# A change to a kernel

A Trainium2 kernel in Tile for eight cores. Each change is traced through the code before it is run; then its result is given, and at the end why.

## The inputs

From the reference program:

~~~python
kernel_name = 'mk_conv_seq_d1_conv_nchw256_40551f'
~~~

The reference program's inputs, by name, type and shape, before any split over the cores:

~~~text
x: bfloat16 [16, 256, 96, 96]
L0_conv_prototypes: bfloat16 [1, 16, 256]
L0_conv_pos_embed: bfloat16 [1, 256, 64, 64]
L0_conv_q_w: bfloat16 [256, 256]
L0_conv_q_b: bfloat16 [256]
L0_conv_k_w: bfloat16 [256, 256]
L0_conv_k_b: bfloat16 [256]
L0_conv_v_w: bfloat16 [256, 256]
L0_conv_v_b: bfloat16 [256]
L0_conv_out_w: bfloat16 [256, 256]
L0_conv_out_b: bfloat16 [256]
L0_conv_dw_w: bfloat16 [256, 1, 3, 3]
L0_conv_bn_g: bfloat16 [256]
L0_conv_bn_b: bfloat16 [256]
L0_conv_bn_mean: bfloat16 [256]
L0_conv_bn_var: bfloat16 [256]
L0_conv_gn_g: bfloat16 [256]
L0_conv_gn_b: bfloat16 [256]
~~~

## The kernel

This version passes the check below.

~~~python
import numpy as np
import ml_dtypes
import concourse.bass as bass
from concourse import mybir
from concourse.expressions_rust import smax, smin
from concourse.libnrt import PhysicalAddress
from concourse.replica_groups import get_dma_mask_from_physical, logical_to_physical_core_id
BF = mybir.dt.bfloat16
F32 = mybir.dt.float32
ACT = mybir.ActivationFunctionType
ALU = mybir.AluOpType
AX = mybir.AxisListType
ET = mybir.EngineType
NCORES = 8
B, C, H, W, P = 16, 256, 96, 96, 16
HW = H * W
AB = [1, 2, 3, 4, 5, 6, 7, 8, 0]
NA = len(AB)
SR = H // NCORES
SP_ = SR * W
NSL = 4
UQ = HW // 2
DEPTH = 3
EPS = 1e-5
SCALE = C ** -0.5
def input_shard_spec():
    return {}
def _consts():
    ident = np.eye(128, dtype=np.float32)
    s0 = np.zeros((128, 98), np.float32)
    s1 = np.zeros((128, 98), np.float32)
    for w in range(96):
        s0[w, w + 1] = 1
        s1[w, w] = 1
    u6 = np.zeros((128, 96), np.float32)
    for w in range(96):
        k, r = divmod(w, 3)
        for j, v in {0: ((2 * k - 1, 1), (2 * k, 5)), 1: ((2 * k, 3), (2 * k + 1, 3)),
                     2: ((2 * k + 1, 5), (2 * k + 2, 1))}[r]:
            u6[min(max(j, 0), 63), w] += v
    e = np.zeros((128, 2, 256), np.float32)
    mo = np.zeros((128, 2), np.float32)
    for j in range(2):
        for r in range(4):
            dy = r - j
            for p in range(P):
                if 0 <= dy <= 2:
                    e[dy * 3 + 0, j, r * 16 + p] = 1
                    e[dy * 3 + 1, j, 64 + r * 16 + p] = 1
                    e[dy * 3 + 2, j, 128 + r * 16 + p] = 1
                if dy == 1:
                    mo[64 + r * 16 + p, j] = 1
    cb = np.concatenate([ident, s0, s1, u6, e.reshape(128, 512)], axis=1).astype(ml_dtypes.bfloat16)
    blk = np.kron(np.eye(4, dtype=np.float32), np.ones((32, 32), np.float32)) / (32.0 * HW)
    cf = np.concatenate([blk, mo], axis=1).astype(np.float32)
    m = np.ones((8, 14), np.float32)
    m[0, 0] = 0
    m[7, 13] = 0
    return cb, cf, m
def kernel(tc, ins, outs):
    nc = tc.nc
    out = outs[0]
    x = ins["x"]
    I = {k[len("L0_conv_"):]: v for k, v in ins.items() if k.startswith("L0_conv_")}
    cbn, cfn, mn = _consts()
    cb_d = nc.inline_tensor(cbn, name="cst_b")
    cf_d = nc.inline_tensor(cfn, name="cst_f")
    m_d = nc.inline_tensor(mn, name="cst_m")
    from contextlib import ExitStack
    with ExitStack() as es:
        sb = es.enter_context(tc.sbuf_pool(name="sb", bufs=1))
        wk = es.enter_context(tc.sbuf_pool(name="wk", bufs=2))
        pcv = es.enter_context(tc.psum_pool(name="pcv", bufs=2))
        py = es.enter_context(tc.psum_pool(name="py", bufs=1))
        pm = es.enter_context(tc.psum_pool(name="pm", bufs=2))
        slots = [sb.tile([128, HW], BF, name=f"slot{k}") for k in range(NSL)]
        xB = sb.tile([128, 2, HW], BF, name="xB")
        xA = [sb.tile([128, 2, 14, W], BF, name=f"xA{b}") for b in range(NA)]
        stx = [sb.tile([128, 16], F32, name=f"stx{b}") for b in range(NA)]
        rst = [sb.tile([128, 8, 16], F32, name=f"rst{b}") for b in range(NA)]
        PLA = sb.tile([96, 15, 16], BF, name="PLA")
        PLB = sb.tile([96, 8, SR * 16], BF, name="PLB")
        cb = sb.tile([128, cbn.shape[1]], BF, name="cb")
        cf = sb.tile([128, cfn.shape[1]], F32, name="cf")
        mA = sb.tile([96, 14], F32, name="mA")
        prot = sb.tile([16, C], BF, name="prot")
        imB = sb.tile([128, 48, 98], BF, name="imB")
        scratch, off = imB[:].rearrange("p a b -> p (a b)"), [0]
        def carve(*shape):
            n = int(np.prod(shape))
            v = scratch[:, off[0]:off[0] + n]
            off[0] += n + n % 2
            if len(shape) == 2:
                return v.rearrange("p (a b) -> p a b", b=shape[1])
            return v.rearrange("p (a b c) -> p a b c", b=shape[1], c=shape[2])
        kw, qw, vw, ow = carve(2, C), carve(2, C), carve(2, C), carve(2, C)
        posA = carve(2, 10, 64)
        Msb, owT = carve(2, C), carve(2, C)
        dwr = sb.tile([128, 2, 9], BF, name="dwr")
        obr = sb.tile([1, C], BF, name="obr")
        names = ["k_b", "q_b", "v_b", "bn_g", "bn_b", "bn_mean", "bn_var", "gn_g", "gn_b"]
        vc = sb.tile([128, len(names), 2], BF, name="vc")
        ident, S0, S1, U6 = cb[:, 0:128], cb[0:96, 128:226], cb[0:96, 226:324], cb[0:64, 324:420]
        E = [cb[0:9, 420 + 256 * j:676 + 256 * j] for j in range(2)]
        blk, mo = cf[:, 0:128], [cf[:, 128 + j:129 + j] for j in range(2)]
        xr = x.rearrange("b (h p) r w -> b p h r w", p=128)
        xrow = x.rearrange("b c r w -> (b c r) w")
        posr = I["pos_embed"].rearrange("o (h p) i j -> (o p) h i j", p=128)
        w2 = lambda n: I[n].rearrange("(h p) e -> p h e", p=128)
        v2 = lambda n: I[n].rearrange("(h p) -> p h", p=128)
        nc.sync.dma_start(out=kw, in_=w2("k_w"))
        nc.scalar.dma_start(out=qw, in_=w2("q_w"))
        nc.scalar.dma_start(out=cb[:], in_=cb_d[:, :])
        nc.scalar.dma_start(out=ow, in_=w2("out_w"))
        pida = nc.scalar.partition_id()
        nc.sync.dma_start(out=prot[:], in_=I["prototypes"][0])
        pid = nc.sync.partition_id()
        nc.sync.dma_start(out=posA[:, :, 1:9, :], in_=posr[:, :, bass.ds(pid * 8, 8), :])
        nc.scalar.dma_start(out=posA[:, :, 0:1, :], in_=posr[:, :, bass.ds(smax(pida * 8 - 1, 0), 1), :])
        nc.scalar.dma_start(out=posA[:, :, 9:10, :], in_=posr[:, :, bass.ds(smin(pida * 8 + 8, 63), 1), :])
        nc.scalar.dma_start(out=vw, in_=w2("v_w"))
        def load_strip(b):
            if AB[b]:
                src = xrow[bass.ds(pid * SR + (AB[b] * C * H - 1), C * H), :].rearrange("(h p r) w -> p h r w", p=128, r=H)
                nc.sync.dma_start(out=xA[b][:], in_=src[:, :, 0:14, :])
            else:
                top = smax(pid * SR - 1, 0)
                bot = smin(pid * SR + SR, H - 1)
                nc.sync.dma_start(out=xA[b][:, :, 1:13, :], in_=xr[0][:, :, bass.ds(pid * SR, SR), :])
                nc.sync.dma_start(out=xA[b][:, :, 0:1, :], in_=xr[0][:, :, bass.ds(top, 1), :])
                nc.sync.dma_start(out=xA[b][:, :, 13:14, :], in_=xr[0][:, :, bass.ds(bot, 1), :])
        load_strip(0)
        nc.sync.dma_start(out=mA[:], in_=m_d[bass.ds(pid, 1), :].broadcast_to([96, 14]))
        with nc.allow_non_contiguous_dma("vectors"):
            order = ["k_b", "q_b", "v_b", "out_b", "dw_w", "bn_var", "bn_g", "bn_mean", "bn_b", "gn_g", "gn_b"]
            for n in order:
                if n == "out_b":
                    nc.gpsimd.dma_start(out=obr[:], in_=I["out_b"].rearrange("(o c) -> o c", o=1))
                elif n == "dw_w":
                    nc.gpsimd.dma_start(out=dwr[:], in_=I["dw_w"].rearrange("(h p) o a b -> p h (o a b)", p=128))
                else:
                    nc.gpsimd.dma_start(out=vc[:, names.index(n), :], in_=v2(n))
        nc.sync.dma_start(out=cf[:], in_=cf_d[:, :])
        for b in range(1, NA):
            load_strip(b)
        mhalf = sb.tile([128, 2], F32, name="mhalf")
        nc.vector.memset(mhalf[:], -0.5)
        ENG = {ET.PE, ET.DVE, ET.Activation, ET.Pool}
        es.enter_context(tc.manual_schedule(engines=ENG))
        ones = sb.tile([1, 128], BF, name="ones")
        zw = sb.tile([128, 2, 384], BF, name="zw")
        e0 = sb.tile([1, 2], F32, name="e0")
        nc.vector.memset(zw[:], 0.0)
        nc.vector.memset(ones[:], 1.0)
        nc.vector.memset(e0[:], 0.0)
        for b in range(NA):
            nc.vector.memset(stx[b][:], 0.0)
        nc.scalar.activation(out=e0[:], in_=e0[:], func=ACT.Exp)
        warm = py.tile([128, 2, 512], F32, name="yp")
        def busy(n):
            for k in range(n):
                nc.tensor.matmul(warm[:, k % 2, :], lhsT=zw[:, 0, 0:128], rhs=zw[:].rearrange("p a b -> p (a b)")[:, 0:512], start=True, stop=True)
        kb_bc = sb.tile([128, 2, 16], BF, name="kb_bc")
        vb_bc = sb.tile([128, 2, 128], BF, name="vb_bc")
        protT = sb.tile([128, 2, 16], BF, name="protT")
        protR = sb.tile([128, 2, 8, 16], BF, name="protR")
        AT = sb.tile([128, 2, 16], BF, name="AT")
        Mq = sb.tile([128, 2], BF, name="Mq")
        a0 = sb.tile([1, 16], BF, name="a0")
        M2 = sb.tile([128, 2, C], BF, name="M2")
        vf = sb.tile([128, len(names), 2], F32, name="vf")
        inv = sb.tile([128, 2], F32, name="inv")
        beta = sb.tile([128, 2], F32, name="beta")
        dws = sb.tile([128, 2, 9], BF, name="dws")
        dwT = sb.tile([9, C], BF, name="dwT")
        VR = sb.tile([128, C], F32, name="VR")
        GA = sb.tile([64, 160], BF, name="GA")
        t6 = sb.tile([96, 5, 2, 16], F32, name="t6")
        t3 = sb.tile([96, 4, 16], F32, name="t3")
        busy(7)
        t = pm.tile([128, 2, 16], BF, name="pm")
        for h in range(2):
            nc.tensor.transpose(t[:, h, :], prot[:, h * 128:(h + 1) * 128], ident[0:16, 0:16])
        nc.vector.tensor_copy(out=protT[:], in_=t[:])
        nc.vector.tensor_copy(out=kb_bc[:], in_=vc[:, 0, :].unsqueeze(2).broadcast_to([128, 2, 16]))
        tM = pcv.tile([128, 2, 512], F32, name="cv")
        for h in range(2):
            for d in range(2):
                nc.tensor.matmul(tM[:, h, 0:C], lhsT=kw[:, d, h * 128:(h + 1) * 128], rhs=qw[:, d, :], start=d == 0, stop=d == 1)
        for h in range(2):
            nc.vector.tensor_copy(out=Msb[:, h, :], in_=tM[:, h, 0:C])
        to = pcv.tile([128, 4, 512], BF, name="cv")
        for d in range(2):
            for c in range(2):
                nc.tensor.transpose(to[:, 2 * d, c * 128:(c + 1) * 128], ow[:, c, d * 128:(d + 1) * 128], ident)
        nc.scalar.copy(out=owT, in_=to[:].rearrange("p (d z) q -> p d z q", z=2)[:, :, 0, 0:C])
        busy(3)
        ta = pm.tile([128, 2, 16], F32, name="pm")
        for h in range(2):
            for d in range(2):
                nc.tensor.matmul(ta[:, h, :], lhsT=qw[:, d, h * 128:(h + 1) * 128], rhs=kb_bc[:, d, :], start=not (h or d), stop=False)
        for h in range(2):
            for d in range(2):
                nc.tensor.matmul(ta[:, h, :], lhsT=Msb[:, d, h * 128:(h + 1) * 128], rhs=protT[:, d, :], start=False, stop=bool(h and d))
        nc.vector.tensor_scalar(out=AT[:], in0=ta[:], scalar1=SCALE, scalar2=None, op0=ALU.mult)
        tq = pm.tile([128, 2], F32, name="pm")
        for h in range(2):
            for d in range(2):
                nc.tensor.matmul(tq[:, h:h + 1], lhsT=kw[:, d, h * 128:(h + 1) * 128], rhs=vc[:, 1, d:d + 1], start=d == 0, stop=d == 1)
        nc.scalar.copy(out=Mq[:], in_=tq[:])
        t2 = pcv.tile([128, 2, 512], F32, name="cv")
        for h in range(2):
            for d in range(2):
                nc.tensor.matmul(t2[:, h, 0:C], lhsT=vw[:, d, h * 128:(h + 1) * 128], rhs=owT[:, d, :], start=d == 0, stop=d == 1)
        nc.scalar.copy(out=M2[:], in_=t2[:, :, 0:C])
        tg = pm.tile([64, 10, 16], F32, name="pm")
        for i in range(10):
            for h in range(2):
                nc.tensor.matmul(tg[:, i, :], lhsT=posA[:, h, i, :], rhs=AT[:, h, :], start=not (i or h), stop=False)
        ta = pm.tile([1, 16], F32, name="pm")
        for d in range(2):
            nc.tensor.matmul(ta[:], lhsT=vc[:, 1, d:d + 1], rhs=kb_bc[:, d, :], start=d == 0, stop=False)
        for d in range(2):
            nc.tensor.matmul(ta[:], lhsT=Mq[:, d:d + 1], rhs=protT[:, d, :], start=False, stop=d == 1)
        nc.vector.tensor_scalar(out=a0[:], in0=ta[:], scalar1=SCALE, scalar2=None, op0=ALU.mult)
        def logit_rows(lg, rows, first=False):
            for k, (i, b, r) in enumerate(rows):
                for h in range(2):
                    nc.tensor.matmul(lg[:, i, :], lhsT=xA[b][:, h, r, :], rhs=AT[:, h, :], start=first and not (k or h), stop=False)
        def add_position(lg, n):
            for k in range(n):
                nc.tensor.matmul(lg[:, 14 * k:14 * k + 14, :].rearrange("p r q -> p (r q)"), lhsT=ident[0:96, 0:96],
                                 rhs=PLA[:, 0:14, :].rearrange("p r q -> p (r q)"), start=False, stop=k == n - 1)
        nc.tensor.matmul(tg[:], lhsT=ones[:, 0:64], rhs=a0[:].unsqueeze(1).broadcast_to([1, 10, 16]), start=False, stop=True)
        nc.vector.tensor_copy(out=GA[:], in_=tg[:].rearrange("p i q -> p (i q)"))
        nc.vector.tensor_copy(out=vb_bc[:], in_=vc[:, 2, :].unsqueeze(2).broadcast_to([128, 2, 128]))
        nc.vector.tensor_copy(out=protR[:], in_=protT[:].unsqueeze(2).broadcast_to([128, 2, 8, 16]))
        lg0 = pm.tile([96, 14, 16], F32, name="pm")
        logit_rows(lg0, [(r, 0, r) for r in range(7)], True)
        t = pm.tile([96, 160], F32, name="pm")
        nc.tensor.matmul(t[:], lhsT=U6, rhs=GA[:], start=True, stop=True)
        logit_rows(lg0, [(r, 0, r) for r in range(7, 14)])
        nc.vector.tensor_scalar(out=t6[:].rearrange("p a b q -> p (a b q)"), in0=t[:], scalar1=1.0 / 36, scalar2=None, op0=ALU.mult)
        plv = PLA[:].rearrange("p (k r) q -> p k r q", r=3)
        nc.vector.tensor_scalar(out=t3[:], in0=t6[:, 1:5, 0, :], scalar1=3.0, scalar2=None, op0=ALU.mult)
        nc.vector.scalar_tensor_tensor(out=plv[:, :, 0, :], in0=t6[:, :, 0, :], scalar=5.0, in1=t6[:, :, 1, :], op0=ALU.mult, op1=ALU.add)
        nc.vector.scalar_tensor_tensor(out=plv[:, :, 1, :], in0=t6[:, :, 1, :], scalar=5.0, in1=t6[:, :, 0, :], op0=ALU.mult, op1=ALU.add)
        nc.vector.scalar_tensor_tensor(out=plv[:, 0:4, 2, :], in0=t6[:, 0:4, 1, :], scalar=3.0, in1=t3[:], op0=ALU.mult, op1=ALU.add)
        def soft1(lg, n):
            L = wk.tile([96, 28, 16], F32, name="L")
            s = wk.tile([96, 28], F32, name="s")
            nc.vector.tensor_reduce(out=s[:, 0:n], in_=lg[:, 0:n], axis=AX.X, op=ALU.max)
            nc.vector.tensor_tensor(out=L[:, 0:n], in0=lg[:, 0:n], in1=s[:, 0:n].unsqueeze(2).broadcast_to([96, n, 16]), op=ALU.subtract)
            nc.scalar.activation(out=L[:, 0:n], in_=L[:, 0:n], func=ACT.Exp)
            return L
        def soft2(L, n, attn_out, mask=None):
            r_ = wk.tile([96, 28], F32, name="rr")
            nc.vector.tensor_reduce(out=r_[:, 0:n], in_=L[:, 0:n], axis=AX.X, op=ALU.add)
            nc.vector.reciprocal(out=r_[:, 0:n], in_=r_[:, 0:n])
            if mask is not None:
                for k in range(0, n, 14):
                    nc.vector.tensor_tensor(out=r_[:, k:k + 14], in0=r_[:, k:k + 14], in1=mask, op=ALU.mult)
            nc.vector.tensor_tensor(out=attn_out, in0=L[:, 0:n], in1=r_[:, 0:n].unsqueeze(2).broadcast_to([96, n, 16]), op=ALU.mult)
        tv_ = pcv.tile([128, C], F32, name="cv")
        for d in range(2):
            nc.tensor.matmul(tv_[:], lhsT=protR[:, d].rearrange("p a q -> p (a q)"), rhs=M2[:, d, :], start=d == 0, stop=False)
        for d in range(2):
            nc.tensor.matmul(tv_[:], lhsT=vb_bc[:, d, :], rhs=owT[:, d, :], start=False, stop=False)
        nc.tensor.matmul(tv_[:], lhsT=ones[:], rhs=obr[:], start=False, stop=True)
        nc.scalar.copy(out=VR[:], in_=tv_[:])
        add_position(lg0, 1)
        nc.vector.tensor_copy(out=vf[:], in_=vc[:])
        nc.gpsimd.tensor_scalar(out=inv[:], in0=vf[:, 6, :], scalar1=EPS, scalar2=None, op0=ALU.add)
        nc.gpsimd.tensor_tensor(out=inv[:], in0=inv[:], in1=mhalf[:], op=ALU.pow)
        L0 = soft1(lg0, 14)
        lg1 = pm.tile([96, 14, 16], F32, name="pm")
        logit_rows(lg1, [(r, 1, r) for r in range(14)], True)
        add_position(lg1, 1)
        nc.vector.tensor_tensor(out=inv[:], in0=inv[:], in1=vf[:, 3, :], op=ALU.mult)
        nc.vector.tensor_tensor(out=dws[:], in0=dwr[:], in1=inv[:].unsqueeze(2).broadcast_to([128, 2, 9]), op=ALU.mult)
        att0 = wk.tile([96, 28, 16], BF, name="attnA")
        soft2(L0, 14, att0[:, 0:14], mask=mA[:])
        t = pcv.tile([9, 2, 128], BF, name="cv")
        for h in range(2):
            nc.tensor.transpose(t[:, h, :], dws[:, h, :], ident)
        nc.vector.tensor_copy(out=dwT[:], in_=t[:].rearrange("p h q -> p (h q)"))
        L1 = soft1(lg1, 14)
        W1, W2, WO = [], [], []
        for j in range(2):
            t = pcv.tile([128, 2, 512], F32, name="cv")
            nc.tensor.matmul(t[:, 0, 0:C], lhsT=E[j][:, 0:128], rhs=dwT[:], start=True, stop=True)
            nc.tensor.matmul(t[:, 1, 0:C], lhsT=E[j][:, 128:256], rhs=dwT[:], start=True, stop=True)
            w12 = sb.tile([128, 2, C], BF, name=f"w12_{j}")
            wo = sb.tile([128, C], BF, name=f"wo_{j}")
            nc.vector.tensor_tensor(out=w12[:], in0=t[:, :, 0:C], in1=VR[:].unsqueeze(1).broadcast_to([128, 2, C]), op=ALU.mult)
            nc.scalar.activation(out=wo[:], in_=VR[:], func=ACT.Copy, scale=mo[j])
            W1.append(w12[:, 0, :])
            W2.append(w12[:, 1, :])
            WO.append(wo)
        nc.vector.tensor_tensor(out=beta[:], in0=inv[:], in1=vf[:, 5, :], op=ALU.mult)
        nc.vector.tensor_tensor(out=beta[:], in0=vf[:, 4, :], in1=beta[:], op=ALU.subtract)
        nc.gpsimd.memset(xB[:].rearrange("p h f -> p (h f)").bitcast(F32), 0.0)
        def load_xB(q, after):
            bsrc = xr.rearrange("b p h r w -> b p h (r w)")[bass.ds(pid + (NA - 1), 1)]
            cs = slice(q * 24 * W, (q + 1) * 24 * W)
            ins = nc.sync.dma_start(out=xB[:, :, cs], in_=bsrc[:, :, :, cs].rearrange("o p h f -> (o p) h f"), cond=pid > 0)
            tc.add_manual_dep(ins.ins, after.ins.name, mybir.DependencyInfo(mybir.DependencyClass.Sync, mybir.DependencyReason.DATA),
                              reason="the sums go first")
        def im2col(attn, im, g0, n2):
            t = pcv.tile([128, 2, 512], F32, name="cv")
            for k in range(2):
                for g in range(n2):
                    r = 2 * (g0 + k * n2 + g)
                    a = attn[:, r:r + 4, :].rearrange("p r q -> p (r q)")
                    nc.tensor.matmul(t[0:64, k, g * 98:(g + 1) * 98], lhsT=a, rhs=S0, start=True, stop=True)
                    nc.tensor.matmul(t[64:128, k, g * 98:(g + 1) * 98], lhsT=a, rhs=S1, start=True, stop=True)
            nc.scalar.copy(out=im[:, g0:g0 + 2 * n2, :].rearrange("p (k g) w -> p k (g w)", k=2), in_=t[:, :, 0:98 * n2])
        def conv_pe(im, h, xv, g0, ng, between=None, fill=0):
            hs = slice(h * 128, (h + 1) * 128)
            n = ng * W
            cv = pcv.tile([128, 2, 512], F32, name="cv")
            for k in range(fill):
                nc.tensor.matmul(cv[:, k % 2, :], lhsT=zw[:, 0, 0:128], rhs=zw[:].rearrange("p a b -> p (a b)")[:, 0:512], start=True, stop=True)
            i0, i2 = im[:, g0:g0 + ng, 0:96], im[:, g0:g0 + ng, 2:98]
            for j in range(2):
                nc.tensor.matmul(cv[:, j, 0:n], lhsT=W1[j][:, hs], rhs=i0, start=True, stop=False)
                nc.tensor.matmul(cv[:, j, 0:n], lhsT=W2[j][:, hs], rhs=i2, start=False, stop=True)
            if between:
                between()
            yp = py.tile([128, 2, 512], F32, name="yp")
            for j in range(2):
                nc.tensor.matmul(yp[:, j, 0:n], lhsT=ident, rhs=xv[:, g0:g0 + ng, j, :], start=True, stop=False)
                nc.tensor.matmul(yp[:, j, 0:n], lhsT=WO[j][:, hs], rhs=i0, start=False, stop=True)
            return cv, yp, h, xv, g0, ng
        def conv_post(c, acc, hook=lambda: None):
            cv, yp, h, xv, g0, ng = c
            n = ng * W
            g = wk.tile([128, 2, 384], BF, name="g")
            nc.scalar.activation(out=g[:, :, 0:n], in_=cv[:, :, 0:n], func=ACT.Gelu, bias=beta[:, h:h + 1])
            for j in range(2):
                last = nc.vector.scalar_tensor_tensor(
                    out=xv[:, g0:g0 + ng, j, :], in0=yp[:, j, 0:n].rearrange("p (g w) -> p g w", w=W), scalar=1.0,
                    in1=g[:, j, 0:n].rearrange("p (g w) -> p g w", w=W), op0=ALU.mult, op1=ALU.add, accum_out=acc[:, j:j + 1])
                hook()
            return last
        def affine(mean, msq, gamma, shift, sc, pool_pow):
            I32 = mybir.dt.int32
            m, v, a, b_ = (sc[:, k] for k in range(4))
            tt, ts, stt = nc.vector.tensor_tensor, nc.vector.tensor_scalar, nc.vector.scalar_tensor_tensor
            nc.vector.tensor_copy(out=m, in_=mean)
            yield
            tt(out=v, in0=m, in1=m, op=ALU.mult)
            yield
            stt(out=v, in0=msq, scalar=EPS, in1=v, op0=ALU.add, op1=ALU.subtract)
            yield
            if pool_pow:
                nc.gpsimd.tensor_scalar(out=v, in0=v, scalar1=EPS, scalar2=None, op0=ALU.max)
                nc.gpsimd.tensor_tensor(out=a, in0=v, in1=mhalf[:], op=ALU.pow)
            else:
                ts(out=v, in0=v, scalar1=EPS, scalar2=None, op0=ALU.max)
                yield
                ts(out=a.bitcast(I32), in0=v.bitcast(I32), scalar1=1, scalar2=None, op0=ALU.arith_shift_right)
                yield
                ts(out=a.bitcast(I32), in0=a.bitcast(I32), scalar1=-1.0, scalar2=float(0x5F3759DF), op0=ALU.mult, op1=ALU.add)
                yield
                for _ in range(3):
                    tt(out=b_, in0=a, in1=a, op=ALU.mult)
                    yield
                    stt(out=b_, in0=b_, scalar=-0.5, in1=v, op0=ALU.mult, op1=ALU.mult)
                    yield
                    stt(out=a, in0=b_, scalar=1.5, in1=a, op0=ALU.add, op1=ALU.mult)
                    yield
            tt(out=a, in0=a, in1=gamma, op=ALU.mult)
            yield
            tt(out=b_, in0=m, in1=a, op=ALU.mult)
            yield
            tt(out=b_, in0=shift, in1=b_, op=ALU.subtract)
            yield
        junk = sb.tile([128, SP_], BF, name="junk")
        yA = [xA[b][:, :, 1:13, :].rearrange("p h r w -> p h (r w)") for b in range(NA)]
        NU = 2 * NA
        NSUB = 2 * NSL
        grp = [list(range(8))]
        nsem = 1 + NA + 4 + NSL + NU + 2 * NSUB
        with tc.collective(replica_groups=grp, shared_outs=[PLB[:], *(r[:] for r in rst), *(s[:] for s in slots)], sems=nsem) as cc:
            it = iter(cc.sems)
            take = lambda n: [next(it) for _ in range(n)]
            s_pl, = take(1)
            s_st, s_first, s_land, s_open = take(NA), take(4), take(NSL), take(NU)
            s_sub, s_credit = take(NSUB), take(NSUB)
            inc = cc.remote_dma_broadcast_einops(PLB[:], PLA[:, 1:13, :].rearrange("p r q -> p (r q)"), remote_sem=s_pl,
                                                 repeat="R p f -> S p R f")
            cc.wait_inc(s_pl, inc, acquire=[PLB[:]])
            outr = out.rearrange("b (h p) r w -> b h p (r w)", p=128)
            def route(arm, to):
                src = arm.pa.phys % 128
                dst = logical_to_physical_core_id(arm.logical - arm.logical % 8 + to, arm.node_id_4)
                pa = PhysicalAddress.from_phys(dst, node_id=arm.node_id_4)
                m = get_dma_mask_from_physical(src, dst)
                assert m.bit_count() == (16 if (to or arm.logical) % 8 < 4 else 8), (arm, to)
                return dict(pid=pa.pnc, routing_id=pa.rid), m
            def columns(at):
                im = wk.tile([128, 6, 98], BF, name="imA")
                im2col(at, im, 0, 3)
                return im
            def finish(bs):
                nb = len(bs)
                tot = wk.tile([128, 8], F32, name="tot")
                for i, b in enumerate(bs):
                    nc.vector.tensor_reduce(out=tot[:, 4 * i:4 * i + 4], in_=rst[b][:].rearrange("p r (k q) -> p k r q", q=4),
                                            axis=AX.XY, op=ALU.add)
                    yield
                t = pm.tile([128, 4 * nb], F32, name="pm")
                nc.tensor.matmul(t[:], lhsT=blk, rhs=tot[:, 0:4 * nb], start=True, stop=True)
                yield
                tv = t[:].rearrange("p (b h k) -> p b h k", h=2, k=2)
                sct = wk.tile([128, 4, 4], F32, name="sc")
                sc = sct[:, :, 0:2 * nb].rearrange("p k (b h) -> p k b h", h=2)
                bc = lambda v: v.unsqueeze(1).broadcast_to([128, nb, 2])
                yield from affine(tv[:, :, :, 0], tv[:, :, :, 1], bc(vf[:, 7, :]), bc(vf[:, 8, :]), sc, bs == [0])
                for i, b in enumerate(bs):
                    for h in range(2):
                        nc.vector.tensor_scalar(out=yA[b][:, h, :], in0=yA[b][:, h, :], scalar1=sct[:, 2, 2 * i + h:2 * i + h + 1],
                                                scalar2=sct[:, 3, 2 * i + h:2 * i + h + 1], op0=ALU.mult, op1=ALU.add)
                        yield
            def stats_send(b):
                inc = cc.remote_dma_broadcast_einops(rst[b][:], stx[b][:], remote_sem=s_st[b], repeat="R p f -> S p R f")
                cc.wait_inc(s_st[b], inc, acquire=[rst[b][:]])
            strips = lambda u: slots[u % NSL][:, SP_:8 * SP_]
            def incs(r):
                return 16 if r < 4 else 8
            arrivals = sum(incs(r) for r in range(1, 8))
            def arm_strip(arm, b, stores):
                rank = arm.logical % 8
                npc = 2 if b == 0 else 1
                n = SP_ // npc
                if rank:
                    to, m = route(arm, 0)
                reused = [h for h in range(2) if 2 * b + h >= NSL]
                if not rank:
                    for h in reused:
                        for r in range(1, 8):
                            to, m = route(arm, r)
                            cc.remote_sem_update(s_open[2 * b + h], dma_engine_mask=m & -m, release=[strips(2 * b + h)], **to)
                for h in range(2):
                    u = 2 * b + h
                    land = slots[u % NSL][:, SP_:8 * SP_].rearrange("p (r f) -> p r f", r=7)
                    if rank:
                        if h in reused:
                            cc.wait_inc(s_open[u], 1, block_collective=True)
                        for k in range(npc):
                            cc.remote_dma(land[:, rank - 1, k * n:(k + 1) * n], yA[b][:, h, k * n:(k + 1) * n],
                                          remote_sem=s_first[2 * h + k] if b == 0 else s_land[u % NSL], dma_engine_mask=m, **to)
                    else:
                        o = outr[AB[b], h]
                        store(stores, o[:, 0:SP_], yA[b][:, h, :])
                        for k in range(npc):
                            src = land[:, :, k * n:(k + 1) * n]
                            cc.wait_inc(s_first[2 * h + k] if b == 0 else s_land[u % NSL], arrivals, acquire=[src])
                            store(stores, o[:, SP_:].rearrange("p (r f) -> p r f", r=7)[:, :, k * n:(k + 1) * n], src)
            def store(stores, dst, src):
                ins = nc.sync.dma_start(out=dst, in_=src)
                if len(stores) >= DEPTH:
                    tc.add_manual_dep(ins.ins, stores[-DEPTH].ins.name,
                                      mybir.DependencyInfo(mybir.DependencyClass.Sync, mybir.DependencyReason.DATA),
                                      reason="few stores queued, so that a slot's release is not behind them")
                stores.append(ins)
            units = [(h, s, q) for h in range(2) for s in (1, 4, 2, 6, 3, 5, 7) for q in range(2)]
            def arm_units(arm, stores):
                rank = arm.logical % 8
                if rank:
                    to, m = route(arm, 0)
                for v, (h, s, q) in enumerate(units):
                    k = v % NSUB
                    land = slots[k // 2][:, (k % 2) * UQ:(k % 2 + 1) * UQ]
                    if rank == s:
                        cc.wait_inc(s_credit[k], 1, block_collective=True)
                        cc.remote_dma(land, xB[:, h, q * UQ:(q + 1) * UQ], remote_sem=s_sub[k], dma_engine_mask=m, **to)
                    elif not rank:
                        to, m = route(arm, s)
                        cc.remote_sem_update(s_credit[k], dma_engine_mask=m & -m, release=[land], **to)
                        cc.wait_inc(s_sub[k], incs(s), acquire=[land])
                        store(stores, outr[s + (NA - 1), h][:, q * UQ:(q + 1) * UQ], land)
            def send_strip(b):
                for arm in tc.SwitchCoreId([ET.Pool, ET.SP]):
                    arm_strip(arm, b, [])
            ims = {0: columns(att0)}
            at1 = wk.tile([96, 28, 16], BF, name="attnA")
            soft2(L1, 14, at1[:, 0:14], mask=mA[:])
            ats = {1: at1[:, 0:14]}
            running = []
            def hook(n=1):
                for _ in range(n):
                    if running and next(running[0], running) is running:
                        running.pop(0)
            def drain():
                while running:
                    hook()
            blks = [(h, q) for h in range(2) for q in range(2)]
            groups = {1: [2, 3], 3: [4, 5], 5: [6, 7], 7: [8]}
            spread = {}
            for b, bs in groups.items():
                rows = [(14 * i + r, m, r) for i, m in enumerate(bs) for r in range(14)]
                at_ = [(b, 0), (b, 1)] if b == 1 else [(b - 1, 1), (b - 1, 2), (b - 1, 3), (b, 0), (b, 1)]
                for i, key in enumerate(at_):
                    spread[key] = (b, rows[i * len(rows) // len(at_):(i + 1) * len(rows) // len(at_)], i == 0)
            lgs = {}
            def between(b, k):
                if (b, k) not in spread:
                    return None
                def run():
                    g, rows, first = spread[b, k]
                    if first:
                        lgs[g] = pm.tile([96, 28, 16], F32, name="pm")
                    logit_rows(lgs[g], rows, first)
                return run
            for b in range(NA):
                xv = [xA[b][:, h, 1:13, :].rearrange("p (g j) w -> p g j w", j=2) for h in range(2)]
                st = stx[b][:].rearrange("p (h k q) -> p h k q", h=2, k=2)
                def square(k):
                    h, q = blks[k]
                    nc.scalar.activation(out=junk[:, 0:SP_ // 2], in_=yA[b][:, h, q * (SP_ // 2):(q + 1) * (SP_ // 2)], func=ACT.Square,
                                         accum_out=st[:, h, 1, q:q + 1])
                block = lambda k: conv_pe(ims[b], blks[k][0], xv[blks[k][0]], 3 * blks[k][1], 3, between(b, k), fill=1)
                c = block(0)
                for k in range(4):
                    if k == 3 and b in (1, 2):
                        running.append(finish([b - 1]))
                        drain()
                    if (b, k) in ((3, 2), (5, 1), (8, 1)):
                        running.append(finish({3: [2], 5: [3, 4], 8: [5, 6]}[b]))
                        if b == 3:
                            drain()
                            send_strip(2)
                    nxt = block(k + 1) if k < 3 else None
                    h, q = blks[k]
                    done = conv_post(c, st[:, h, 0, 2 * q:2 * q + 2], hook)
                    if k == 0 and 2 <= b < 6:
                        load_xB(b - 2, done)
                    c = nxt
                    if k:
                        square(k - 1)
                    if b in groups and k == 1:
                        bs = groups[b]
                        n = 14 * len(bs)
                        add_position(lgs[b], len(bs))
                        Lg = soft1(lgs[b], n)
                    if b in groups and k == 2:
                        at = wk.tile([96, 28, 16], BF, name="attnA")
                        soft2(Lg, n, at[:, 0:n], mask=mA[:])
                        ats.update({m: at[:, 14 * i:14 * i + 14] for i, m in enumerate(bs)})
                if b + 1 < NA:
                    ims[b + 1] = columns(ats[b + 1])
                square(3)
                stats_send(b)
                if b in (1, 2):
                    send_strip(b - 1)
                if b == 5:
                    drain()
                    send_strip(3)
                if b == 6:
                    send_strip(4)
            drain()
            running.append(finish([NA - 2, NA - 1]))
            drain()
            at = sb.tile([96, 98, 16], BF, name="attnB")
            nc.vector.memset(at[:, 0:1, :], 0.0)
            nc.vector.memset(at[:, 97:98, :], 0.0)
            pl = PLB[:].rearrange("p a (r q) -> p (a r) q", q=16)
            def logits_B(q):
                lg = pm.tile([96, 24, 16], F32, name="pm")
                for r in range(24):
                    for h in range(2):
                        nc.tensor.matmul(lg[:, r, :], lhsT=xB[:, h, (24 * q + r) * W:(24 * q + r + 1) * W], rhs=AT[:, h, :],
                                         start=not (r or h), stop=False)
                nc.tensor.matmul(lg[:].rearrange("p r q -> p (r q)"), lhsT=ident[0:96, 0:96],
                                 rhs=pl[:, 24 * q:24 * q + 24, :].rearrange("p r q -> p (r q)"), start=False, stop=True)
                return lg
            lgs = [logits_B(0), logits_B(1)]
            Ls = [soft1(lgs[0], 24)]
            for q in range(4):
                if q < 3:
                    Ls.append(soft1(lgs[q + 1], 24))
                if q < 2:
                    lgs.append(logits_B(q + 2))
                soft2(Ls[q], 24, at[:, 1 + 24 * q:25 + 24 * q, :])
            cols = lambda g: im2col(at, imB, 8 * g, 4)
            cols(0)
            for h in range(2):
                sums = wk.tile([128, 24], F32, name="sums")
                sq = wk.tile([128, 12], F32, name="sq")
                st2 = wk.tile([128, 2], F32, name="st2")
                xv = xB[:, h, :].rearrange("p (g j w) -> p g j w", j=2, w=W)
                def square(g):
                    nc.scalar.activation(out=junk[:, 0:8 * W], in_=xB[:, h, g * 8 * W:(g + 1) * 8 * W], func=ACT.Square,
                                         accum_out=sq[:, g:g + 1])
                c = conv_pe(imB, h, xv, 0, 4)
                for g in range(12):
                    if h == 0 and g % 2 == 1 and g < 11:
                        cols((g + 1) // 2)
                    nxt = conv_pe(imB, h, xv, 4 * g + 4, 4) if g < 11 else None
                    conv_post(c, sums[:, 2 * g:2 * g + 2])
                    c = nxt
                    if g:
                        square(g - 1)
                square(11)
                nc.vector.tensor_reduce(out=st2[:, 0:1], in_=sums[:], axis=AX.X, op=ALU.add)
                nc.vector.tensor_reduce(out=st2[:, 1:2], in_=sq[:], axis=AX.X, op=ALU.add)
                t = pm.tile([128, 2], F32, name="pm")
                nc.tensor.matmul(t[:], lhsT=blk, rhs=st2[:], start=True, stop=True)
                sc = wk.tile([128, 4, 1], F32, name="scB")
                for _ in affine(t[:, 0:1], t[:, 1:2], vf[:, 7, h:h + 1], vf[:, 8, h:h + 1], sc, False):
                    pass
                for q in range(2):
                    cs = slice(q * UQ, (q + 1) * UQ)
                    nc.vector.tensor_scalar(out=xB[:, h, cs], in0=xB[:, h, cs], scalar1=sc[:, 2, 0:1], scalar2=sc[:, 3, 0:1],
                                            op0=ALU.mult, op1=ALU.add)
            for b in range(5, NA):
                send_strip(b)
            for arm in tc.SwitchCoreId([ET.Pool, ET.SP]):
                arm_units(arm, [])
~~~

## The check

Each version is built for the chip and then run in the instruction-level simulator with its race detector on. The run must end, and the outputs must be finite and agree with the reference within bounds. A version can fail by a data race, a semaphore race, a deadlock, NaN or inf, wrong values, a read of memory that it has not written, or a refusal by the build. The simulator fills memory that was never written with NaN and refuses most reads of bytes that still belong to an earlier tile. Tile gives a tile its slot at its first write; tiles of one tag take their slots in the order in which the code first writes them, while other ready work may be reordered; a deadlock over slots is found when the kernel is built.

## Change 1, to the kernel above

~~~diff
--- before.py
+++ after.py
@@ -18,7 +18,7 @@
 NA = len(AB)
 SR = H // NCORES
 SP_ = SR * W
-NSL = 4
+NR = 16
 UQ = HW // 2
 DEPTH = 3
 EPS = 1e-5
@@ -73,7 +73,7 @@
         pcv = es.enter_context(tc.psum_pool(name="pcv", bufs=2))
         py = es.enter_context(tc.psum_pool(name="py", bufs=1))
         pm = es.enter_context(tc.psum_pool(name="pm", bufs=2))
-        slots = [sb.tile([128, HW], BF, name=f"slot{k}") for k in range(NSL)]
+        slots = [sb.tile([128, HW], BF, name=f"slot{k}") for k in range(NR // 4)]
         xB = sb.tile([128, 2, HW], BF, name="xB")
         xA = [sb.tile([128, 2, 14, W], BF, name=f"xA{b}") for b in range(NA)]
         stx = [sb.tile([128, 16], F32, name=f"stx{b}") for b in range(NA)]
@@ -273,9 +273,8 @@
         nc.gpsimd.tensor_scalar(out=inv[:], in0=vf[:, 6, :], scalar1=EPS, scalar2=None, op0=ALU.add)
         nc.gpsimd.tensor_tensor(out=inv[:], in0=inv[:], in1=mhalf[:], op=ALU.pow)
         L0 = soft1(lg0, 14)
-        lg1 = pm.tile([96, 14, 16], F32, name="pm")
+        lg1 = pm.tile([96, 28, 16], F32, name="pm")
         logit_rows(lg1, [(r, 1, r) for r in range(14)], True)
-        add_position(lg1, 1)
         nc.vector.tensor_tensor(out=inv[:], in0=inv[:], in1=vf[:, 3, :], op=ALU.mult)
         nc.vector.tensor_tensor(out=dws[:], in0=dwr[:], in1=inv[:].unsqueeze(2).broadcast_to([128, 2, 9]), op=ALU.mult)
         att0 = wk.tile([96, 28, 16], BF, name="attnA")
@@ -284,7 +283,8 @@
         for h in range(2):
             nc.tensor.transpose(t[:, h, :], dws[:, h, :], ident)
         nc.vector.tensor_copy(out=dwT[:], in_=t[:].rearrange("p h q -> p (h q)"))
-        L1 = soft1(lg1, 14)
+        logit_rows(lg1, [(14 + r, 2, r) for r in range(14)])
+        add_position(lg1, 2)
         W1, W2, WO = [], [], []
         for j in range(2):
             t = pcv.tile([128, 2, 512], F32, name="cv")
@@ -297,6 +297,7 @@
             W1.append(w12[:, 0, :])
             W2.append(w12[:, 1, :])
             WO.append(wo)
+        L1 = soft1(lg1, 28)
         nc.vector.tensor_tensor(out=beta[:], in0=inv[:], in1=vf[:, 5, :], op=ALU.mult)
         nc.vector.tensor_tensor(out=beta[:], in0=vf[:, 4, :], in1=beta[:], op=ALU.subtract)
         nc.gpsimd.memset(xB[:].rearrange("p h f -> p (h f)").bitcast(F32), 0.0)
@@ -378,15 +379,14 @@
             yield
         junk = sb.tile([128, SP_], BF, name="junk")
         yA = [xA[b][:, :, 1:13, :].rearrange("p h r w -> p h (r w)") for b in range(NA)]
-        NU = 2 * NA
-        NSUB = 2 * NSL
+        NSUB = NR // 2
         grp = [list(range(8))]
-        nsem = 1 + NA + 4 + NSL + NU + 2 * NSUB
+        nsem = 1 + 2 * NA + NR + 2 * NSUB
         with tc.collective(replica_groups=grp, shared_outs=[PLB[:], *(r[:] for r in rst), *(s[:] for s in slots)], sems=nsem) as cc:
             it = iter(cc.sems)
             take = lambda n: [next(it) for _ in range(n)]
             s_pl, = take(1)
-            s_st, s_first, s_land, s_open = take(NA), take(4), take(NSL), take(NU)
+            s_st, s_land, s_open = take(NA), take(NR), take(NA)
             s_sub, s_credit = take(NSUB), take(NSUB)
             inc = cc.remote_dma_broadcast_einops(PLB[:], PLA[:, 1:13, :].rearrange("p r q -> p (r q)"), remote_sem=s_pl,
                                                  repeat="R p f -> S p R f")
@@ -417,7 +417,7 @@
                 sct = wk.tile([128, 4, 4], F32, name="sc")
                 sc = sct[:, :, 0:2 * nb].rearrange("p k (b h) -> p k b h", h=2)
                 bc = lambda v: v.unsqueeze(1).broadcast_to([128, nb, 2])
-                yield from affine(tv[:, :, :, 0], tv[:, :, :, 1], bc(vf[:, 7, :]), bc(vf[:, 8, :]), sc, bs == [0])
+                yield from affine(tv[:, :, :, 0], tv[:, :, :, 1], bc(vf[:, 7, :]), bc(vf[:, 8, :]), sc, bs in ([0], [1]))
                 for i, b in enumerate(bs):
                     for h in range(2):
                         nc.vector.tensor_scalar(out=yA[b][:, h, :], in0=yA[b][:, h, :], scalar1=sct[:, 2, 2 * i + h:2 * i + h + 1],
@@ -426,38 +426,32 @@
             def stats_send(b):
                 inc = cc.remote_dma_broadcast_einops(rst[b][:], stx[b][:], remote_sem=s_st[b], repeat="R p f -> S p R f")
                 cc.wait_inc(s_st[b], inc, acquire=[rst[b][:]])
-            strips = lambda u: slots[u % NSL][:, SP_:8 * SP_]
             def incs(r):
                 return 16 if r < 4 else 8
-            arrivals = sum(incs(r) for r in range(1, 8))
+            def ring(v, n=1):
+                k = v % NR
+                return slots[k // 4][:, (k % 4) * 2 * SP_:(k % 4 + n) * 2 * SP_]
             def arm_strip(arm, b, stores):
                 rank = arm.logical % 8
-                npc = 2 if b == 0 else 1
-                n = SP_ // npc
+                unit = lambda r: 7 * b + r - 1
+                o = outr[AB[b]].rearrange("h p f -> p h f")
                 if rank:
                     to, m = route(arm, 0)
-                reused = [h for h in range(2) if 2 * b + h >= NSL]
-                if not rank:
-                    for h in reused:
-                        for r in range(1, 8):
-                            to, m = route(arm, r)
-                            cc.remote_sem_update(s_open[2 * b + h], dma_engine_mask=m & -m, release=[strips(2 * b + h)], **to)
-                for h in range(2):
-                    u = 2 * b + h
-                    land = slots[u % NSL][:, SP_:8 * SP_].rearrange("p (r f) -> p r f", r=7)
-                    if rank:
-                        if h in reused:
-                            cc.wait_inc(s_open[u], 1, block_collective=True)
-                        for k in range(npc):
-                            cc.remote_dma(land[:, rank - 1, k * n:(k + 1) * n], yA[b][:, h, k * n:(k + 1) * n],
-                                          remote_sem=s_first[2 * h + k] if b == 0 else s_land[u % NSL], dma_engine_mask=m, **to)
-                    else:
-                        o = outr[AB[b], h]
-                        store(stores, o[:, 0:SP_], yA[b][:, h, :])
-                        for k in range(npc):
-                            src = land[:, :, k * n:(k + 1) * n]
-                            cc.wait_inc(s_first[2 * h + k] if b == 0 else s_land[u % NSL], arrivals, acquire=[src])
-                            store(stores, o[:, SP_:].rearrange("p (r f) -> p r f", r=7)[:, :, k * n:(k + 1) * n], src)
+                    v = unit(rank)
+                    if v >= NR:
+                        cc.wait_inc(s_open[b], 1, block_collective=True)
+                    for h in range(2):
+                        cc.remote_dma(ring(v)[:, h * SP_:(h + 1) * SP_], yA[b][:, h, :], remote_sem=s_land[v % NR], dma_engine_mask=m, **to)
+                    return
+                for r in range(1, 8):
+                    if unit(r) >= NR:
+                        to, m = route(arm, r)
+                        cc.remote_sem_update(s_open[b], dma_engine_mask=m & -m, release=[ring(unit(r))], **to)
+                store(stores, o[:, :, 0:SP_], yA[b])
+                for r in range(1, 8):
+                    land = ring(unit(r))
+                    cc.wait_inc(s_land[unit(r) % NR], 2 * incs(r), acquire=[land])
+                    store(stores, o[:, :, r * SP_:(r + 1) * SP_], land.rearrange("p (h f) -> p h f", h=2))
             def store(stores, dst, src):
                 ins = nc.sync.dma_start(out=dst, in_=src)
                 if len(stores) >= DEPTH:
@@ -472,7 +466,7 @@
                     to, m = route(arm, 0)
                 for v, (h, s, q) in enumerate(units):
                     k = v % NSUB
-                    land = slots[k // 2][:, (k % 2) * UQ:(k % 2 + 1) * UQ]
+                    land = ring(2 * v, 2)
                     if rank == s:
                         cc.wait_inc(s_credit[k], 1, block_collective=True)
                         cc.remote_dma(land, xB[:, h, q * UQ:(q + 1) * UQ], remote_sem=s_sub[k], dma_engine_mask=m, **to)
@@ -486,8 +480,8 @@
                     arm_strip(arm, b, [])
             ims = {0: columns(att0)}
             at1 = wk.tile([96, 28, 16], BF, name="attnA")
-            soft2(L1, 14, at1[:, 0:14], mask=mA[:])
-            ats = {1: at1[:, 0:14]}
+            soft2(L1, 28, at1[:], mask=mA[:])
+            ats = {1: at1[:, 0:14], 2: at1[:, 14:28]}
             running = []
             def hook(n=1):
                 for _ in range(n):
@@ -497,11 +491,11 @@
                 while running:
                     hook()
             blks = [(h, q) for h in range(2) for q in range(2)]
-            groups = {1: [2, 3], 3: [4, 5], 5: [6, 7], 7: [8]}
+            groups = {2: [3, 4], 4: [5, 6], 6: [7, 8]}
             spread = {}
             for b, bs in groups.items():
                 rows = [(14 * i + r, m, r) for i, m in enumerate(bs) for r in range(14)]
-                at_ = [(b, 0), (b, 1)] if b == 1 else [(b - 1, 1), (b - 1, 2), (b - 1, 3), (b, 0), (b, 1)]
+                at_ = [(b - 1, 2), (b - 1, 3), (b, 0), (b, 1)]
                 for i, key in enumerate(at_):
                     spread[key] = (b, rows[i * len(rows) // len(at_):(i + 1) * len(rows) // len(at_)], i == 0)
             lgs = {}
@@ -514,6 +508,8 @@
                         lgs[g] = pm.tile([96, 28, 16], F32, name="pm")
                     logit_rows(lgs[g], rows, first)
                 return run
+            begin = {(4, 0): [2], (6, 0): [3, 4], (8, 0): [5, 6]}
+            send = {(4, 2): 2, (6, 2): 3}
             for b in range(NA):
                 xv = [xA[b][:, h, 1:13, :].rearrange("p (g j) w -> p g j w", j=2) for h in range(2)]
                 st = stx[b][:].rearrange("p (h k q) -> p h k q", h=2, k=2)
@@ -527,14 +523,14 @@
                     if k == 3 and b in (1, 2):
                         running.append(finish([b - 1]))
                         drain()
-                    if (b, k) in ((3, 2), (5, 1), (8, 1)):
-                        running.append(finish({3: [2], 5: [3, 4], 8: [5, 6]}[b]))
-                        if b == 3:
-                            drain()
-                            send_strip(2)
+                    if (b, k) in begin:
+                        running.append(finish(begin[b, k]))
+                    if (b, k) in send:
+                        drain()
+                        send_strip(send[b, k])
                     nxt = block(k + 1) if k < 3 else None
                     h, q = blks[k]
-                    done = conv_post(c, st[:, h, 0, 2 * q:2 * q + 2], hook)
+                    done = conv_post(c, st[:, h, 0, 2 * q:2 * q + 2], lambda: hook(3))
                     if k == 0 and 2 <= b < 6:
                         load_xB(b - 2, done)
                     c = nxt
@@ -555,13 +551,8 @@
                 stats_send(b)
                 if b in (1, 2):
                     send_strip(b - 1)
-                if b == 5:
-                    drain()
-                    send_strip(3)
-                if b == 6:
+                if b == 7:
                     send_strip(4)
-            drain()
-            running.append(finish([NA - 2, NA - 1]))
             drain()
             at = sb.tile([96, 98, 16], BF, name="attnB")
             nc.vector.memset(at[:, 0:1, :], 0.0)
@@ -584,6 +575,7 @@
                 if q < 2:
                     lgs.append(logits_B(q + 2))
                 soft2(Ls[q], 24, at[:, 1 + 24 * q:25 + 24 * q, :])
+            running.append(finish([NA - 2, NA - 1]))
             cols = lambda g: im2col(at, imB, 8 * g, 4)
             cols(0)
             for h in range(2):
@@ -599,7 +591,7 @@
                     if h == 0 and g % 2 == 1 and g < 11:
                         cols((g + 1) // 2)
                     nxt = conv_pe(imB, h, xv, 4 * g + 4, 4) if g < 11 else None
-                    conv_post(c, sums[:, 2 * g:2 * g + 2])
+                    conv_post(c, sums[:, 2 * g:2 * g + 2], lambda: hook(3))
                     c = nxt
                     if g:
                         square(g - 1)
@@ -615,7 +607,8 @@
                     cs = slice(q * UQ, (q + 1) * UQ)
                     nc.vector.tensor_scalar(out=xB[:, h, cs], in0=xB[:, h, cs], scalar1=sc[:, 2, 0:1], scalar2=sc[:, 3, 0:1],
                                             op0=ALU.mult, op1=ALU.add)
-            for b in range(5, NA):
-                send_strip(b)
             for arm in tc.SwitchCoreId([ET.Pool, ET.SP]):
-                arm_units(arm, [])
+                stores = []
+                for b in range(5, NA):
+                    arm_strip(arm, b, stores)
+                arm_units(arm, stores)
~~~

### Trace

1. The hunks in order.
   - `NSL = 4` becomes `NR = 16`, and `slots` is still four tiles of [128, 9216] bf16.
   - `lg1` grows from 14 to 28 rows in one `pm` tile. Strip 2's logits join it, and `soft1(lg1, 28)` moves below the W loop.
   - The semaphores are recut: 9 `s_st`, 16 `s_land`, 9 `s_open`, 8 `s_sub`, 8 `s_credit`.
   - `finish([1])` takes the Pool power path.
   - `arm_strip` is rewritten over `ring(v)`, one landing area per sender with both halves. `arm_units` addresses through `ring(2 * v, 2)`.
   - `at1` feeds strips 1 and 2, and `groups`/`spread` are recut.
   - `begin` and `send` set new times, and hooks run three steps.
   - `finish([7, 8])` runs inside phase B.
   - Strips 5 to 8 and the units share one switch with one `stores` list.

2. Are any names left dangling? `NSL`, `NU`, `s_first`, `strips` and `arrivals` have no use left in the new text. `NSUB = NR // 2` is 8, as 2 * 4 was. The semaphores number 1 + 18 + 16 + 16 = 51. The takes are 1, then 9 + 16 + 9, then 8 + 8, which also make 51, so `next(it)` never runs dry.

3. `lg1` size and accumulation bits. 28 * 16 * 4 = 1792 bytes, within a 2 KiB bank. Only the first matmul (k = 0, h = 0) carries `start=True`. The Trainium skill's PSUM page says this clears the bits of the whole bank over the written quadrants, so rows 14 to 27, written later with `start=False`, overwrite at h = 0 and add at h = 1. Between the two `logit_rows` calls the PE writes only `t` from `pcv`, another bank. `add_position(lg1, 2)` adds `PLA[:, 0:14]` to rows 0–13 and 14–27. PLA rows 0 to 13 are all written by the `plv` lines; row 14 is neither written nor read. DVE first reads in `soft1`, after the last add. The sums are right.

4. Who writes `xA[2]` before its new early read? `for b in range(1, NA): load_strip(b)` stands ahead, and Tile orders the DMA against the matmul. Strip 2's conv, which overwrites rows 1 to 12, comes much later.

5. The `attnA` rotation (two buffers). `att0` takes one and `at1` the other. Group 2's `at` is written at (2,2) over `att0`, read last in `columns(att0)`. Group 4's at (4,2) goes over `at1`, whose last read is `columns(ats[2])` at the end of b = 1. Group 6's at (6,2) goes over group 2's, last read for strip 4 at the end of b = 3. Each key exists in time: `ats[3]` is set at (2,2) and read at the end of b = 2; `ats[7]` is set at (6,2) and read at the end of b = 6.

6. `spread`. Group 2 has keys (1,2), (1,3), (2,0), (2,1), seven rows each of 28. `block(1)` of b = 2 is traced at k = 0, so all 28 rows are issued before `add_position` at k = 1. Strip 3's logits finish before strip 3's conv; strip 8's finish in block (6,1).

7. Can `pm` (two buffers) lock? The `lgs[2]` tile is live from block (1,2) to `soft1` at (2,1), and inside that span `finish([0])` takes one tile and frees it in `affine`. `finish([1])` comes at (2,3), after. For b = 4, `lgs[4]` is live and `finish([2])` takes the second; six steps run in the first `conv_post`: reduce, matmul, copy, square, `stt`, max. The fifth is the last reader of `t`. No third tile is asked for before `soft1` at (4,1). b = 6 repeats this, with two reduces, so the release falls on the sixth step. In phase B the four `logits_B` tiles are consumed before `finish([7, 8])` begins. No cycle closes here.

8. Is each `finish` complete before its send? `finish([2])` starts at (4,0), is drained at (4,2), then `send_strip(2)`. [3,4] starts at (6,0) and is drained at (6,2) before strip 3; strip 4 goes at b = 7. [5,6] starts at (8,0), drained after the loop. [7,8] has no drain of its own. Its yields: 2 reduces, 1 matmul, 18 in `affine` (3 + 3 + 9 + 3), 4 normalisations, so 25. Each phase-B `conv_post` with `lambda: hook(3)` advances six, so it ends in the fifth of 24 calls.

9. Pool path for [1]. `v` and `a` are [128, 1, 2] in SBUF against `mhalf` [128, 2], the same operands `finish([0])` gives, and none is in PSUM. Engine and memory are legal, as the copy `m` and the `stt` on DVE already took the PSUM data out.

10. Ring geometry. `SP_` is 1152, so an entry is 2304 and four make 9216. Entry 15 is `slots[3][:, 6912:9216]`. `ring(2v, 2)` starts at k % 4 of 0 or 2 and has 4608 = `UQ`; v = 27 gives k = 6, `slots[1][:, 4608:9216]`, never across a tile. `land.rearrange("p (h f) -> p h f", h=2)` is [128, 2, 1152], matching `o[:, :, r * SP_:(r + 1) * SP_]`; r = 7 ends at 9216.

11. Can a sender overwrite an entry not yet stored? Strip 2: unit 14 and 15 (ranks 1, 2) are first uses. Unit 16 (rank 3) reuses entry 0, last holding unit 0. Rank 3 waits `s_open[2]`, which rank 0 raises with `release=[ring(16)]`, behind the store that read entry 0. Strip 8: units 56 to 62 reuse 40 to 46, strips 5 and 6, whose stores stand earlier in the same arm. Both sides test the same `unit(r) >= NR`, so every wait has its one increment.

12. Can `s_land` be met by the wrong increments? Entry 0 gets 2 * 16 from rank 1, then unit 16 from rank 3. The second pair cannot leave before `s_open[2]`, which follows the store, which follows the wait. The pair of DMAs for h = 0 and 1 share the semaphore, but the wait asks for their full sum, `2 * incs(r)`. Ranks 4 to 7 give 8 each, so 16, matching `incs`. How `wait_inc` keeps its running total is not printed; the recurring waits are all in rank 0's arm.

13. A circular wait between cores? Rank 0 sends all of strip b's opens before waiting on its landings, and those opens need only stores of earlier units. A rank blocked at `s_open[b]` has already issued the earlier strips and statistics that rank 0 needs. In the merged arm, `stores[-DEPTH]` always points to an older store. The first unit's credit needs units 48 and 49 stored, both older. It drains forward.

14. `load_xB` keeps its hooks at (2..5, 0), before phase B reads. `yA[b]` stored as [128, 2, 1152] is the written rows 1 to 12 only.

15. Weighing: no fault was met. The riskiest new access is the remote write into a reused ring entry with its shared `s_land`; it is closed by `cc.remote_sem_update(s_open[b], dma_engine_mask=m & -m, release=[ring(unit(r))], **to)`. The remaining doubt lies in the unprinted builder's handling of releases and cumulative waits. The forecast is a pass.

Verdict before the run: it passes the check (chance of passing: 83 in 100).

### Result

The version deadlocked.

~~~text
concourse.bass_interp.DeadlockException: Deadlock detected!
Tile yp_4695 (needed by I-4696, InstMatmult from kernel.py::333) is waiting for a slot of tag 'yp' (without tag= or offset=, a tile's tag is its name) of pool 'py' (bufs=1); all of that tag's slots are held by yp_4670.
If the tiles on a line above must be live at the same time, raise bufs= for their tag or give some of them another tag.
Core 0, ins I-4697, InstMatmult from kernel.py::334 deadlocked waiting for instruction I-4696, InstMatmult from kernel.py::333 to start in instruction I-4697
Core 0, ins I-4698, InstMatmult from kernel.py::333 deadlocked waiting for instruction I-4697, InstMatmult from kernel.py::334 to start in instruction I-4698
Core 0, ins I-4699, InstMatmult from kernel.py::334 deadlocked waiting for instruction I-4697, InstMatmult from kernel.py::334 to start in instruction I-4699
Core 0, ins I-4699, InstMatmult from kernel.py::334 deadlocked waiting for instruction I-4698, InstMatmult from kernel.py::333 to start in instruction I-4699
Core 0, ins I-4706, InstMatmult from kernel.py::414 deadlocked waiting for instruction I-4699, InstMatmult from kernel.py::334 to start in instruction I-4706
Core 0, ins I-4708, InstTensorCopy from kernel.py::351 deadlocked waiting for instruction I-4706, InstMatmult from kernel.py::414 to complete in instruction I-4708
Core 0, ins I-4709, InstTensorScalarPtr from kernel.py::342 deadlocked waiting for instruction I-4708, InstTensorCopy from kernel.py::351 to start in instruction I-4709
Core 0, ins I-4710, InstTensorTensor from kernel.py::353 deadlocked waiting for instruction I-4708, InstTensorCopy from kernel.py::351 to complete in instruction I-4710
Core 0, ins I-4710, InstTensorTensor from kernel.py::353 deadlocked waiting for instruction I-4709, InstTensorScalarPtr from kernel.py::342 to start in instruction I-4710
Core 0, ins I-4711, InstTensorScalarPtr from kernel.py::355 deadlocked waiting for inst
~~~

## Trying a fix

The message shows yp_4695 waiting for the sole `py` slot, held by yp_4670. `finish([2])` starts at (4,0). PE gets `block(1)`, whose yp matmuls are I-4696 to I-4699, and only then the statistics matmul I-4706. On DVE, `lambda: hook(3)` runs after j = 0 and places reduce and the `affine` copy I-4708 before the j = 1 add I-4709, the last reader of yp_4670. So I-4708 waits for I-4706, that for the yp matmuls, and those for I-4709 behind I-4708. With one step per hook, the copy fell in the next `conv_post`. The change to three steps set this off; pairs escape by their second reduce. A repair must put both adds before any copy. Doing so in `conv_post` covers both callers. The message is cut after I-4711.

~~~diff
--- before.py
+++ after.py
@@ -343,5 +343,5 @@
                     out=xv[:, g0:g0 + ng, j, :], in0=yp[:, j, 0:n].rearrange("p (g w) -> p g w", w=W), scalar=1.0,
                     in1=g[:, j, 0:n].rearrange("p (g w) -> p g w", w=W), op0=ALU.mult, op1=ALU.add, accum_out=acc[:, j:j + 1])
-                hook()
+            hook()
             return last
         def affine(mean, msq, gamma, shift, sc, pool_pow):
@@ -531,5 +531,5 @@
                     nxt = block(k + 1) if k < 3 else None
                     h, q = blks[k]
-                    done = conv_post(c, st[:, h, 0, 2 * q:2 * q + 2], lambda: hook(3))
+                    done = conv_post(c, st[:, h, 0, 2 * q:2 * q + 2], lambda: hook(6))
                     if k == 0 and 2 <= b < 6:
                         load_xB(b - 2, done)
@@ -592,5 +592,5 @@
                         cols((g + 1) // 2)
                     nxt = conv_pe(imB, h, xv, 4 * g + 4, 4) if g < 11 else None
-                    conv_post(c, sums[:, 2 * g:2 * g + 2], lambda: hook(3))
+                    conv_post(c, sums[:, 2 * g:2 * g + 2], lambda: hook(6))
                     c = nxt
                     if g:
~~~

Both adds now precede the steps, so the old yp is free before DVE waits for the statistics matmul. Six steps per `conv_post` remain, so every drain and send keeps its place, and the `pm` tile of a pair is still released by the sixth step. No space or semaphore is added. The remaining risk is a fault in the recut ring, its reused `s_land` counts or its opens, which the deadlock may have hidden. Chance of passing: 82 in 100.

The patched version passed the check.

The run confirms the cure in the simulator; the patched version was not run on a chip. Nothing beyond the order of adds and steps changes, and both callers are covered. It gives up the steps' place between the two adds, also for pairs. "With one step per hook, the copy fell in the next `conv_post`" is false for `finish([2])`: before the change, `drain()` ran it whole at (3,2). No run tested the phase-B hunk alone. "A repair must put both adds before any copy" is too strict: a statistics matmul queued on PE ahead of the next block's `yp` matmuls would also have let the copy run before the second add.

## Why change 1 failed

Under `tc.manual_schedule(engines=ENG)`, PE and DVE keep code order, so with `bufs=1` in `py` no DVE step ahead of the tile's last reader may need a matmul queued behind the next `yp`.

Before the change, `drain()` ran single-strip finishes whole, at points where the last `yp` matmuls queued ahead on PE needed only adds that already stood ahead on DVE. The pairs `[3, 4]` and `[5, 6]` began with one step per hook, so the second add stood between matmul and copy; `[7, 8]` was drained whole. The change took `finish([2])` out of that `drain()` as well as running three steps.

On a chip. The build stops while the instructions are being ordered, so no program exists and nothing reaches a chip.

The trace in hindsight. Step 7 went wrong. It listed "reduce, matmul, copy, square, `stt`, max" as "six steps run in the first `conv_post`", but treated them as one run and checked only the two `pm` buffers. It closed with "No cycle closes here" without placing `hook()` inside `for j in range(2)`, between the two readers of `yp`, or asking about `py` with `bufs=1`.

Writing the PE and DVE queues at `(4, 0)` side by side would have shown it. Step 8 likewise counted hooks as a total per `conv_post`, not by position; its 25 yields hold, but they say nothing of the order between the adds. The patched version keeps the same six steps per `conv_post` and moves only their position.

The pairs hide the fault, because their third step is the matmul. Steps 13 and 15 looked for a circular wait only between cores and at releases.

To carry over. When a change adds or moves steps among the readers of a `bufs=1` PSUM tile and the engines keep code order, write the PE and DVE queues side by side. Check that no step ahead of the tile's last reader waits for a matmul queued behind the next user of its slot.
